# A change to a kernel

A Trainium2 kernel in Tile for eight cores. Each change is traced through the code before it is run; then its result is given, and at the end why.

## The inputs

From the reference program:

~~~python
kernel_name = 'mk_vit_tower_d1_tok_img256_r4_f01844'
~~~

The reference program's inputs, by name, type and shape, before any split over the cores:

~~~text
x: bfloat16 [128, 64, 64, 3]
L0_tok_fc0_w: bfloat16 [3, 32]
L0_tok_fc0_b: bfloat16 [32]
L0_tok_ln0_g: bfloat16 [32]
L0_tok_ln0_b: bfloat16 [32]
L0_tok_w1r: bfloat16 [4, 32, 32, 12, 12]
L0_tok_w1i: bfloat16 [4, 32, 32, 12, 12]
L0_tok_w2r: bfloat16 [4, 32, 32, 12, 12]
L0_tok_w2i: bfloat16 [4, 32, 32, 12, 12]
L0_tok_conv_w: bfloat16 [4, 32, 32]
L0_tok_conv_b: bfloat16 [4, 32]
L0_tok_ln_g: bfloat16 [4, 32]
L0_tok_ln_b: bfloat16 [4, 32]
L0_tok_fc1_w: bfloat16 [32, 128]
L0_tok_fc1_b: bfloat16 [128]
L0_tok_fc2_w: bfloat16 [128, 64]
L0_tok_fc2_b: bfloat16 [64]
L0_tok_fc3_w: bfloat16 [64, 1]
L0_tok_fc3_b: bfloat16 [1]
L0_attn_Wq: bfloat16 [64, 64]
L0_attn_bq: bfloat16 [64]
L0_attn_Wk: bfloat16 [64, 64]
L0_attn_bk: bfloat16 [64]
L0_attn_Wv: bfloat16 [64, 64]
L0_attn_bv: bfloat16 [64]
L0_attn_Wo: bfloat16 [64, 64]
L0_attn_bo: bfloat16 [64]
L0_ffn_gamma: bfloat16 [64]
L0_ffn_beta: bfloat16 [64]
L0_ffn_Wr: bfloat16 [64, 8]
L0_ffn_br: bfloat16 [8]
L0_ffn_W1: bfloat16 [8, 64, 128]
L0_ffn_b1: bfloat16 [8, 128]
L0_ffn_W2: bfloat16 [8, 128, 64]
L0_ffn_b2: bfloat16 [8, 64]
~~~

## The kernel

This version passes the check below.

~~~python
import numpy as np
import concourse.bass as bass
from concourse import mybir
_N_CORES = 8
dt = mybir.dt
F16, BF, F32, I32 = dt.float16, dt.bfloat16, dt.float32, dt.int32
AF = mybir.ActivationFunctionType
ALU = mybir.AluOpType
AX = mybir.AxisListType
EPS = 1e-5
def input_shard_spec():
    return {"x": (("core_a", "core_b", "hbm"), None, None, None)}
def _consts():
    c = {}
    n = np.arange(64)
    ky = np.arange(12)
    kx = np.r_[np.arange(12), np.arange(52, 64)]
    p = np.arange(128)
    ident = np.eye(128)
    perm = np.zeros((128, 128))
    j = np.arange(128)
    perm[(j % 4) * 32 + j // 4, j] = 1.0
    blk = (p[:, None] // 32 == p[None, :] // 32).astype(float)
    cmat = ident - blk / 32.0
    ang = 2 * np.pi * np.outer(n, ky) / 64
    df1 = np.zeros((2, 64, 2, 2, 12))
    for t in range(2):
        df1[t, :, t, 0] = np.cos(ang) / 8
        df1[t, :, t, 1] = -np.sin(ang) / 8
    df1 = df1.reshape(128, 48)
    an2 = 2 * np.pi * np.outer(n, kx) / 64
    co, si = np.cos(an2) / 64, np.sin(an2) / 64
    d2r = np.zeros((2, 64, 24, 3, 2))
    d2i = np.zeros((2, 64, 24, 3, 2))
    for t in range(2):
        for v, (a, b) in enumerate(((si, -co), (co, si), (-si, co))):
            d2r[t, :, :, v, t] = a
            d2i[t, :, :, v, t] = b
    co, si = np.cos(an2).T, np.sin(an2).T
    i1r = np.zeros((2, 24, 2, 2, 64))
    i1i = np.zeros((2, 24, 2, 2, 64))
    for t in range(2):
        i1r[t, :, 0, t], i1r[t, :, 1, t] = co, -si
        i1i[t, :, 0, t], i1i[t, :, 1, t] = si, co
    wt = np.where(ky == 0, 1.0, 2.0)[:, None] / 8
    i2 = np.zeros((2, 64, 4, 64))
    for q in range(4):
        i2[0, q * 12:q * 12 + 12, q] = np.cos(ang).T * wt
        i2[1, q * 12:q * 12 + 12, q] = -np.sin(ang).T * wt
    pack = np.zeros((128, 0))
    off = {}
    def put(name, a):
        nonlocal pack
        b = np.zeros((128, a.shape[1]))
        b[:a.shape[0]] = a
        off[name] = (pack.shape[1], a.shape[1])
        pack = np.concatenate([pack, b], 1)
    put("id", ident)
    put("perm", perm)
    put("cmat", cmat)
    put("bd", blk)
    put("df1", df1)
    put("d2r", d2r.reshape(128, 144))
    put("d2i", d2i.reshape(128, 144))
    put("i1r", i1r.reshape(96, 128))
    put("i1i", i1i.reshape(96, 128))
    put("i2", i2.reshape(128, 256))
    put("cr", np.tile(np.eye(32) - 1 / 32, (1, 4)))
    put("w0m", (p[:, None] // 4 == np.arange(32)[None]).astype(float))
    put("mk", (p[:, None] % 4 == np.arange(4)[None]).astype(float))
    c["f16"] = pack.astype(np.float16)
    c["off"] = off
    e = np.zeros((128, 516))
    e[p, 4 * p + 3] = 1.0
    ind = np.zeros((128, 4))
    ind[p, p // 32] = 1 / 32
    import ml_dtypes
    c["bf"] = np.concatenate([e, ind], 1).astype(ml_dtypes.bfloat16)
    c["f32"] = np.eye(128, dtype=np.float32)
    return c
def kernel(tc, ins, outs):
    from contextlib import ExitStack
    with ExitStack() as es:
        _body(es, tc, ins, outs)
def _body(es, tc, ins, outs):
    nc = tc.nc
    sb = lambda name, bufs=1: es.enter_context(tc.sbuf_pool(name=name, bufs=bufs))
    cons = sb("cons")
    yhp = sb("yhp")
    work = sb("work")
    psM = es.enter_context(tc.psum_pool(name="psM", bufs=3))
    psV = es.enter_context(tc.psum_pool(name="psV", bufs=1))
    drp = es.enter_context(tc.tile_pool(name="drp", bufs=1, space=bass.MemoryType.DRAM))
    act, dve, pool, pe, sp = nc.scalar, nc.vector, nc.gpsimd, nc.tensor, nc.sync
    C = _consts()
    d16 = nc.inline_tensor(C["f16"], name="kc16")
    dbf = nc.inline_tensor(C["bf"], name="kcbf")
    d32 = nc.inline_tensor(C["f32"], name="kc32")
    c16 = cons.tile(list(C["f16"].shape), F16, name="c16")
    cbf = cons.tile(list(C["bf"].shape), BF, name="cbf")
    id32 = cons.tile([128, 128], F32, name="id32")
    def newton(pfx, v, shape, out, tags=None):
        x = work.tile(shape, F32, name="x", tag=tags[0] if tags else pfx + "x")
        t = work.tile(shape, F32, name="t", tag=tags[1] if tags else pfx + "t")
        dve.tensor_scalar(out=t[:].bitcast(I32), in0=v.bitcast(I32), scalar1=1, scalar2=None, op0=ALU.logical_shift_right)
        dve.tensor_scalar(out=x[:].bitcast(I32), in0=t[:].bitcast(I32), scalar1=-1.0, scalar2=float(0x5F3759DF),
                          op0=ALU.mult, op1=ALU.add)
        for it in range(2):
            dve.tensor_tensor(out=t[:], in0=x[:], in1=x[:], op=ALU.mult)
            dve.scalar_tensor_tensor(out=t[:], in0=t[:], scalar=-0.5, in1=v, op0=ALU.mult, op1=ALU.mult)
            dve.scalar_tensor_tensor(out=(out if it == 1 else x[:]), in0=t[:], scalar=1.5, in1=x[:], op0=ALU.add, op1=ALU.mult)
    def rsqrt3(pfx, v, shape, out):
        x = work.tile(shape, F32, name="x", tag=pfx + "x")
        t = work.tile(shape, F32, name="t", tag=pfx + "t")
        dve.tensor_scalar(out=t[:].bitcast(I32), in0=v.bitcast(I32), scalar1=1, scalar2=None, op0=ALU.logical_shift_right)
        dve.tensor_scalar(out=x[:].bitcast(I32), in0=t[:].bitcast(I32), scalar1=-1.0, scalar2=float(0x5F3759DF),
                          op0=ALU.mult, op1=ALU.add)
        dve.tensor_tensor(out=t[:], in0=x[:], in1=x[:], op=ALU.mult)
        dve.tensor_tensor(out=t[:], in0=t[:], in1=v, op=ALU.mult)
        dve.scalar_tensor_tensor(out=t[:], in0=t[:], scalar=-10 / 3, in1=t[:], op0=ALU.add, op1=ALU.mult)
        dve.scalar_tensor_tensor(out=out, in0=t[:], scalar=5.0, in1=x[:], op0=ALU.add, op1=ALU.mult)
    Rn = [None]
    X = work.tile([128, 8, 192], BF, name="X", tag="P0")
    xv = ins["x"].rearrange("(h bb tb b) y x c -> h b bb tb y (x c)", h=2, bb=2, tb=2, b=2)
    def load_x(h, tb, q_):
        for bb in range(2):
            i = h * 4 + bb * 2
            q_.dma_start(out=X[tb * 64:tb * 64 + 64, i:i + 2, :], in_=xv[h, :, bb, tb].rearrange("b y f -> y b f"))
    wb = work.tile([128, 5, 32], BF, name="wb", tag="wb")
    for i, (nm, k) in enumerate((("fc0_w", 3), ("fc0_b", 1), ("ln0_g", 1))):
        o = (0, 3, 4)[i]
        src = ins["L0_tok_" + nm]
        src = src[:, :] if k == 3 else src[:].unsqueeze(0)
        sp.dma_start(out=wb[:, o:o + k, :], in_=src.unsqueeze(0).to_broadcast([128, k, 32]))
    load_x(0, 0, sp)
    load_x(0, 1, act)
    sp.dma_start(out=cbf[:], in_=dbf[:, :])
    act.dma_start(out=c16[:], in_=d16[:, :])
    load_x(1, 0, sp)
    load_x(1, 1, act)
    K = lambda n: c16[:, C["off"][n][0]:C["off"][n][0] + C["off"][n][1]]
    ind = cbf[:, 516:520]
    Wt = cons.tile([128, 2, 36, 2, 128], BF, name="Wt")
    def load_raw(l, oh, q_):
        raw = work.tile([128, 16, 12, 12], BF, name="raw", tag="raw")
        for s in range(2):
            for ci, nm in enumerate("ri"):
                r0 = (s * 2 + ci) * 32
                q_.dma_start(out=raw[r0:r0 + 32].rearrange("i o x y -> i (o x y)"),
                             in_=ins[f"L0_tok_w{s + 1}{nm}"][l, :, oh * 16:oh * 16 + 16].rearrange("i o x y -> i (o x y)"))
        return raw
    def load_w(l, raw=None):
        for oh in range(2):
            if raw is None or oh:
                raw = load_raw(l, oh, sp)
                yield
            if oh == 0:
                Rr = work.tile([128, 4, 36, 32], BF, name="Rr", tag="Rr")
                Rn[0] = Rr
            for q in range(4):
                pool.tensor_copy(Rr[:, q, :, oh * 16:oh * 16 + 16].rearrange("p (a x) o -> p a x o", a=3),
                                 raw[:].rearrange("p o x (a q) -> p q a x o", q=4)[:, q])
                if q % 2:
                    yield
    def scatter_w(Rr, part):
        for q, s in ((part // 2, part % 2),):
            for ci in range(2):
                r0 = (s * 2 + ci) * 32
                sp.dma_start(out=Wt[q * 32:q * 32 + 32, s, :, ci, q * 32:q * 32 + 32], in_=Rr[r0:r0 + 32, q])
    raw0 = load_raw(0, 0, pool)
    pool.memset(Wt[:, 0].rearrange("p b c d -> p (b c d)").bitcast(I32), 0)
    dve.memset(Wt[:, 1].rearrange("p b c d -> p (b c d)").bitcast(I32), 0)
    VR = work.tile([26, 128], BF, name="VR")
    dve.memset(VR[0:1], 0.0)
    def vrow(r, v, k, rep, q_):
        q_.dma_start(out=VR[r:r + k, :].rearrange("k (r f) -> k r f", r=rep),
                     in_=v.unsqueeze(1).to_broadcast([k, rep, 128 // rep]))
    vrow(1, ins["L0_tok_ln0_b"][:].unsqueeze(0), 1, 4, sp)
    vrow(2, ins["L0_tok_ln_g"][:, :], 4, 4, act)
    vrow(6, ins["L0_tok_ln_b"][:, :], 4, 4, sp)
    vrow(22, ins["L0_tok_conv_b"][:, :], 4, 4, sp)
    vrow(10, ins["L0_tok_fc1_b"][:].unsqueeze(0), 1, 1, sp)
    vrow(11, ins["L0_ffn_b1"][:, :], 8, 1, sp)
    vrow(19, ins["L0_tok_fc2_b"][:].unsqueeze(0), 1, 2, sp)
    vrow(20, ins["L0_attn_bq"][:].unsqueeze(0), 1, 2, sp)
    vrow(21, ins["L0_attn_bk"][:].unsqueeze(0), 1, 2, sp)
    cw4 = work.tile([32, 4, 4, 32], BF, name="cw4", tag="Bt0")
    for q in range(4):
        sp.dma_start(out=cw4[:, :, q, :], in_=ins["L0_tok_conv_w"].rearrange("l o c -> o l c"))
    wc = work.tile([128, 4, 32], F32, name="wc", tag="xc")
    mu = work.tile([128, 4], F32, name="mu")
    dve.tensor_reduce(out=mu[:], in_=wb[:, 0:4], axis=AX.X, op=ALU.add)
    dve.tensor_scalar(out=mu[:], in0=mu[:], scalar1=1 / 32, scalar2=None, op0=ALU.mult)
    dve.tensor_tensor(out=wc[:], in0=wb[:, 0:4], in1=mu[:].unsqueeze(2).to_broadcast([128, 4, 32]), op=ALU.subtract)
    GG = work.tile([128, 4, 4, 32], F32, name="GG", tag="ty")
    dve.tensor_tensor(out=GG[:], in0=wc[:].unsqueeze(1).to_broadcast([128, 4, 4, 32]),
                      in1=wc[:].unsqueeze(2).to_broadcast([128, 4, 4, 32]), op=ALU.mult)
    Gd = work.tile([128, 4, 4], F32, name="Gd")
    Go = work.tile([128, 4, 4], F32, name="Go")
    dve.tensor_reduce(out=Gd[:], in_=GG[:], axis=AX.X, op=ALU.add)
    dve.tensor_scalar(out=Go[:], in0=Gd[:], scalar1=2 / 32, scalar2=None, op0=ALU.mult)
    dve.tensor_scalar(out=Gd[:], in0=Gd[:], scalar1=1 / 32, scalar2=None, op0=ALU.mult)
    dve.tensor_scalar(out=Gd[:, 3, 3:4], in0=Gd[:, 3, 3:4], scalar1=EPS, scalar2=None, op0=ALU.add)
    Xn = work.tile([128, 8, 4, 64], F16, name="Xn", tag="P1")
    def norm0(h):
        x = [X[:, h * 4:h * 4 + 4, c::3] for c in range(3)]
        u = [work.tile([128, 4, 64], F32, name=f"u{i}", tag=t) for i, t in enumerate(("Bt1", "A0", "A1"))]
        d = lambda i, j: Gd[:, i, j:j + 1]
        o = lambda i, j: Go[:, i, j:j + 1]
        for i in range(3):
            dve.tensor_scalar(out=u[i][:], in0=x[i], scalar1=d(i, i), scalar2=o(i, 3), op0=ALU.mult, op1=ALU.add)
            for j in range(i + 1, 3):
                dve.scalar_tensor_tensor(out=u[i][:], in0=x[j], scalar=o(i, j), in1=u[i][:], op0=ALU.mult, op1=ALU.add)
            dve.tensor_tensor(out=u[i][:], in0=u[i][:], in1=x[i], op=ALU.mult)
        dve.tensor_tensor(out=u[0][:], in0=u[0][:], in1=u[1][:], op=ALU.add)
        dve.scalar_tensor_tensor(out=u[0][:], in0=u[2][:], scalar=d(3, 3), in1=u[0][:], op0=ALU.add, op1=ALU.add)
        r = Xn[:, h * 4:h * 4 + 4, 3, :]
        newton("n0", u[0][:], [128, 4, 64], r, ("M0", "M1"))
        for c in range(3):
            dve.tensor_tensor(out=Xn[:, h * 4:h * 4 + 4, c, :], in0=x[c], in1=r, op=ALU.mult)
    norm0(0)
    W0c = work.tile([128, 32], F32, name="W0c")
    dve.tensor_tensor(out=wc[:], in0=wc[:], in1=K("mk").unsqueeze(2).to_broadcast([128, 4, 32]), op=ALU.mult)
    dve.tensor_reduce(out=W0c[:], in_=wc[:].rearrange("p j c -> p c j"), axis=AX.X, op=ALU.add)
    dve.tensor_tensor(out=W0c[:], in0=W0c[:], in1=wb[:, 4, :], op=ALU.mult)
    W0e = work.tile([128, 32, 32], F16, name="W0e", tag="ty")
    dve.tensor_tensor(out=W0e[:], in0=W0c[:].unsqueeze(1).to_broadcast([128, 32, 32]),
                      in1=K("w0m").unsqueeze(2).to_broadcast([128, 32, 32]), op=ALU.mult)
    xT = work.tile([128, 2, 2, 4, 2, 64], F16, name="xT", tag="H1")
    def x_t(h):
        for yh in range(2):
            ps = psM.tile([128, 512], F32, name="psx", tag=f"m{h}")
            for tb in range(2):
                for c in range(4):
                    o = 4 * (tb * 64 + yh * 32) + 3 - c
                    pe.matmul(ps[:, tb * 256:tb * 256 + 256], lhsT=cbf[:, o:o + 128], rhs=Xn[:, h * 4:h * 4 + 4, c, :],
                              start=(c == 0 and tb == 0), stop=(c == 3 and tb == 1))
            act.copy(out=xT[:, yh, h].rearrange("p i t x -> p t i x"),
                     in_=ps[:].rearrange("p (t a b) -> p t a b", t=2, b=64))
    x_t(0)
    VC = cons.tile([128, 26], F32, name="VC")
    CW = cons.tile([128, 4, 128], F16, name="CW")
    cbias = cons.tile([128, 4], F32, name="cbias")
    def prep_small():
        ps = psM.tile([128, 512], F32, name="psv", tag="m1")
        pe.matmul(ps[:, 0:26], lhsT=VR[:], rhs=K("id")[0:26, 0:26], start=True, stop=True)
        dve.tensor_copy(VC[:], ps[:, 0:26])
        dve.tensor_scalar(out=VC[:, 2:6], in0=VC[:, 2:6], scalar1=0.375, scalar2=None, op0=ALU.mult)
        ps = psM.tile([128, 512], F32, name="psc", tag="m1")
        for l in range(4):
            pe.matmul(ps[:, l * 128:l * 128 + 128], lhsT=cw4[:, l].rearrange("o q c -> o (q c)"), rhs=K("cr")[0:32, :],
                      start=True, stop=True)
        dve.tensor_tensor(out=CW[:], in0=ps[:].rearrange("p (l f) -> p l f", l=4),
                          in1=K("bd").unsqueeze(1).to_broadcast([128, 4, 128]), op=ALU.mult)
        dve.tensor_scalar(out=cbias[:], in0=VC[:, 22:26], scalar1=8.0, scalar2=None, op0=ALU.mult)
    F1W = cons.tile([128, 128], F16, name="F1W")
    f1b = cons.tile([128, 1], F32, name="f1b")
    f2w = cons.tile([128, 64], BF, name="f2w")
    f3w = cons.tile([128, 2], BF, name="f3w")
    f3b = cons.tile([128, 1], BF, name="f3b")
    AW = cons.tile([128, 4, 128], BF, name="AW")
    rows = cons.tile([128, 4, 64], BF, name="rows")
    brr = cons.tile([128, 8], BF, name="brr")
    W1 = cons.tile([128, 8, 128], BF, name="W1")
    W2 = cons.tile([128, 8, 64], BF, name="W2")
    b2r = cons.tile([1, 512], BF, name="b2r")
    WrF = cons.tile([128, 16], F32, name="WrF")
    one64 = cons.tile([128, 64], F32, name="one64")
    one1 = cons.tile([1, 128], BF, name="one1")
    def prep_tail():
        sp.dma_start(out=id32[:], in_=d32[:, :])
        f1w = work.tile([128, 128], BF, name="f1w", tag="tQT")
        for q in range(4):
            sp.dma_start(out=f1w[q * 32:q * 32 + 32, :], in_=ins["L0_tok_fc1_w"][:, :])
        sp.dma_start(out=f2w[:], in_=ins["L0_tok_fc2_w"][:, :])
        pool.memset(f3w[:], 0.0)
        for q in range(2):
            sp.dma_start(out=f3w[q * 64:q * 64 + 64, q:q + 1], in_=ins["L0_tok_fc3_w"][:, :])
        sp.dma_start(out=f3b[:], in_=ins["L0_tok_fc3_b"][:].unsqueeze(0).to_broadcast([128, 1]))
        yield
        BD = work.tile([128, 4, 128], BF, name="BD", tag="ty")
        pool.memset(BD[:], 0.0)
        for i, nm in enumerate(("Wq", "Wk", "Wv", "Wo")):
            for t in range(2):
                sp.dma_start(out=BD[t * 64:t * 64 + 64, i, t * 64:t * 64 + 64], in_=ins["L0_attn_" + nm][:, :])
            yield
        for i, nm in enumerate(("L0_attn_bv", "L0_attn_bo", "L0_ffn_gamma", "L0_ffn_beta")):
            sp.dma_start(out=rows[:, i, :], in_=ins[nm][:].unsqueeze(0).to_broadcast([128, 64]))
        yield
        sp.dma_start(out=brr[:], in_=ins["L0_ffn_br"][:].unsqueeze(0).to_broadcast([128, 8]))
        for t in range(2):
            sp.dma_start(out=W1[t * 64:t * 64 + 64], in_=ins["L0_ffn_W1"].rearrange("e d h -> d e h"))
        yield
        sp.dma_start(out=W2[:], in_=ins["L0_ffn_W2"].rearrange("e h d -> h e d"))
        sp.dma_start(out=b2r[:], in_=ins["L0_ffn_b2"].rearrange("e d -> (e d)").unsqueeze(0))
        WrB = work.tile([128, 16], BF, name="WrB")
        pool.memset(WrB[:], 0.0)
        for t in range(2):
            sp.dma_start(out=WrB[t * 64:t * 64 + 64, t * 8:t * 8 + 8], in_=ins["L0_ffn_Wr"][:, :])
        yield
        dve.tensor_scalar(out=F1W[:], in0=f1w[:], scalar1=VC[:, 5:6], scalar2=None, op0=ALU.mult)
        b3c = work.tile([32, 1], BF, name="b3c")
        dve.tensor_copy(b3c[:], VC[0:32, 9:10])
        ps = psM.tile([128, 512], F32, name="psb", tag="m1")
        pe.matmul(ps[:, 0:1], lhsT=f1w[0:32, :], rhs=b3c[:], start=True, stop=True)
        dve.tensor_tensor(out=f1b[:], in0=ps[:, 0:1], in1=VC[:, 10:11], op=ALU.add)
        yield
        idb = work.tile([128, 128], BF, name="idb", tag="tKT")
        dve.tensor_copy(idb[:], K("id"))
        ps = psM.tile([128, 512], BF, name="psw", tag="m1")
        for i in range(4):
            pe.transpose(ps[:, i * 128:i * 128 + 128], BD[:, i], idb[:])
        dve.tensor_copy(AW[:].rearrange("p a b -> p (a b)"), ps[:])
        dve.tensor_copy(WrF[:], WrB[:])
        pool.memset(one64[:], 1.0)
        pool.memset(one1[:], 1.0)
        yield
    YH = [yhp.tile([128, 8192], F16, name=f"yh{h}") for h in range(2)]
    CP = [cons.tile([96, 64, 32], F16, name=f"cp{h}") for h in range(2)]
    for h in range(2):
        pool.memset(CP[h][:, 48:64, :], 0.0)
    Hs = [None, None]
    def y_mm(hf, l, qd, t, k2, ps):
        H = Hs[hf]
        if l >= 0:
            c0 = qd * 4096 + t * 1024 + k2 * 512
            pe.matmul(ps[:], lhsT=CW[:, l, :], rhs=YH[hf][:, c0:c0 + 512], start=True, stop=False)
        for k in range(2):
            yp = t * 4 + k2 * 2 + k
            o = ps[:, k * 256:k * 256 + 256]
            if l < 0:
                pe.matmul(o, lhsT=W0e[:, yp % 8 * 4:yp % 8 * 4 + 4, :].rearrange("p a b -> p (a b)"),
                          rhs=xT[:, yp // 8, hf, qd * 2:qd * 2 + 2, :, :].rearrange("p a b c -> p (a b c)"), start=(k == 0), stop=(k == 1))
            else:
                r = qd * 64 + yp * 4
                pe.matmul(o, lhsT=H[:, r:r + 4, :].rearrange("p a b -> p (a b)"), rhs=K("i2"), start=False, stop=(k == 1))
    def y_quarter(hf, l, qd, vp):
        yh = YH[hf]
        for t in range(4):
            for k2 in range(2):
                ps = psM.tile([128, 512], F32, name="psy", tag=f"m{hf}")
                y_mm(hf, l, qd, t, k2, ps)
                c0 = qd * 4096 + t * 1024 + k2 * 512
                if l < 0:
                    act.activation(out=yh[:, c0:c0 + 512], in_=ps[:], func=AF.Identity, bias=VC[:, 1:2], scale=1.0)
                else:
                    act.copy(out=yh[:, c0:c0 + 512], in_=ps[:])
                yield
            if l < 0:
                continue
            sq = work.tile([128, 1024], BF, name="sq", tag=f"sq{hf}", bufs=2)
            s0 = qd * 4096 + t * 1024
            dve.tensor_tensor(out=sq[:], in0=yh[:, s0:s0 + 1024], in1=yh[:, s0:s0 + 1024],
                                                            op=ALU.mult)
            for k in range(8):
                ch = t * 8 + k
                pe.matmul(vp[:, qd * 128 + ch:qd * 128 + 128:32], lhsT=sq[:, k * 128:k * 128 + 128], rhs=ind,
                          start=(ch == 0), stop=(ch == 31))
            yield
    def r_chain(hf, qd, vp):
        v = work.tile([128, 128], F32, name="v", tag=f"v{hf}")
        dve.tensor_scalar(out=v[:], in0=vp[:, qd * 128:qd * 128 + 128], scalar1=EPS, scalar2=None, op0=ALU.add)
        r16 = work.tile([128, 4, 32], F16, name="r16", tag=f"r16{hf}", bufs=2)
        rsqrt3(f"n{hf}", v[:], [128, 128], r16[:].rearrange("p a b -> p (a b)"))
        return r16
    def norm_act(hf, l, qd, t2, r16):
        c0 = qd * 4096 + t2 * 2048
        yh = YH[hf]
        rx = work.tile([128, 4, 32, 16], F16, name="rx", tag=f"rx{hf}", bufs=2)
        dve.tensor_copy(rx[:], r16[:, :, t2 * 16:t2 * 16 + 16].unsqueeze(2).to_broadcast([128, 4, 32, 16]))
        rv = rx[:].rearrange("p a c k -> p (a c) k")
        for u in range(2):
            pt = psM.tile([128, 1024], F16, name="prb", tag=f"m{hf}")
            for k in range(8):
                pe.transpose(pt[:, k * 128:k * 128 + 128], rv[:, :, u * 8 + k], K("id"))
            yv = yh[:, c0 + u * 1024:c0 + u * 1024 + 1024]
            dve.tensor_tensor(out=yv, in0=yv, in1=pt[:], op=ALU.mult)
        if l < 3:
            yv = yh[:, c0:c0 + 2048]
            act.activation(out=yv, in_=yv, func=AF.Gelu, scale=VC[:, 2 + l:3 + l], bias=VC[:, 6 + l:7 + l])
    def layer(hf, l):
        if l < 0:
            st = {}
            yield from y_quarter(hf, l, 0, None)
            yield from fwd(hf, 0, st)
            yield from y_quarter(hf, l, 1, None)
            yield from fwd(hf, 1, st)
            yield from inv(hf, 0, st)
            return
        vp = psV.tile([128, 256], F32, name="vp", tag=f"v{hf}")
        yield from y_quarter(hf, l, 0, vp)
        r0 = r_chain(hf, 0, vp)
        yield
        yield from y_quarter(hf, l, 1, vp)
        norm_act(hf, l, 0, 0, r0)
        yield
        r1 = r_chain(hf, 1, vp)
        yield
        norm_act(hf, l, 0, 1, r0)
        yield
        if l == 3:
            for t2 in range(2):
                norm_act(hf, l, 1, t2, r1)
                yield
            return
        st = {}
        f0, f1 = fwd(hf, 0, st), fwd(hf, 1, st)
        for k in range(4):
            next(f0)
            yield
        norm_act(hf, l, 1, 0, r1)
        yield
        for k in range(3):
            next(f0)
            yield
        norm_act(hf, l, 1, 1, r1)
        yield
        yield from f0
        yield from f1
        yield from inv(hf, l + 1, st)
    def fwd(hf, bb, st):
        yh = YH[hf]
        if bb == 0:
            st["B"] = work.tile([128, 3, 72, 8], F16, name="Bt", tag=f"Bt{hf}")
        Bt = st["B"]
        P = work.tile([128, 32, 2, 64], F16, name="P", tag=f"P{hf}")
        for yb in range(2):
            for b in range(2):
                pt = psM.tile([128, 1024], F16, name="ptt", tag=f"m{hf}")
                for k in range(8):
                    c0 = bb * 4096 + (yb * 8 + k) * 256 + b * 128
                    pe.transpose(pt[:, k * 128:k * 128 + 128], yh[:, c0:c0 + 128], K("perm"))
                dve.tensor_copy(
                    P[:, :, b, yb * 32:yb * 32 + 32].rearrange("p c (k q) -> p k c q", q=4),
                    pt[:].rearrange("p (k c q) -> p k c q", k=8, q=4))
                yield
        A = work.tile([128, 48, 32], F16, name="A", tag=f"A{hf}")
        for cg in range(4):
            ps = psM.tile([128, 512], F32, name="pf1", tag=f"m{hf}")
            for c in range(8):
                pe.matmul(ps[:, c * 48:c * 48 + 48], lhsT=P[:, cg * 8 + c].rearrange("p a b -> p (a b)"),
                          rhs=K("df1"), start=(c == 0), stop=(c == 7))
            dve.tensor_copy(A[:, :, cg * 8:cg * 8 + 8], ps[:, 0:384].rearrange("p (c j) -> p j c", j=48))
            yield
        for tb in range(2):
            ps = psM.tile([128, 512], F32, name="pf2", tag=f"m{hf}")
            for a in range(3):
                for ri, kn in enumerate(("d2r", "d2i")):
                    j0 = tb * 24 + ri * 12 + a * 4
                    pe.matmul(ps[:, a * 144:a * 144 + 144], lhsT=A[:, j0:j0 + 4, :].rearrange("p a b -> p (a b)"),
                              rhs=K(kn), start=(a == 0 and ri == 0), stop=(a == 2 and ri == 1))
            b0 = tb * 2 + bb
            act.copy(out=Bt[:, :, :, b0::4],
                     in_=ps[:, 0:432].rearrange("p (a k b) -> p a k b", a=3, b=2))
            yield
    def inv(hf, l, st):
        Bt = st["B"]
        M = work.tile([128, 3, 8, 48], F16, name="M", tag=f"M{hf}")
        for a in range(3):
            ps = psM.tile([128, 512], F32, name="pmx", tag=f"m{hf}")
            for kx in range(24):
                s, x = kx // 12, kx % 12
                bv = Bt[:, a, kx * 3:kx * 3 + 3, :].rearrange("p v b -> p (v b)")
                pe.matmul(ps[:, kx * 16:kx * 16 + 16], lhsT=Wt[:, s, a * 12 + x, 0, :], rhs=bv[:, 8:24],
                          start=(kx == 0), stop=False)
                pe.matmul(ps[:, kx * 16:kx * 16 + 16], lhsT=Wt[:, s, a * 12 + x, 1, :], rhs=bv[:, 0:16],
                          start=False, stop=(kx == 23))
            act.copy(out=M[:, a], in_=ps[:, 0:384].rearrange("p (k b) -> p b k", b=8))
            yield
        dve.tensor_scalar(out=M[0:32, 0, :, 0:1], in0=M[0:32, 0, :, 0:1], scalar1=cbias[0:32, l:l + 1], scalar2=None, op0=ALU.add)
        cp = CP[hf]
        for a in range(3):
            ps = psM.tile([128, 512], F32, name="pt2", tag=f"m{hf}")
            for g in range(4):
                pe.matmul(ps[0:96, g * 128:g * 128 + 128], lhsT=M[:, a, g * 2:g * 2 + 2, :].rearrange("p a b -> p (a b)"),
                          rhs=K("cmat"), start=(g == 0), stop=(g == 3))
            dve.tensor_copy(cp[:, 0:48, :].rearrange("p (g k) o -> p g k o", g=4)[:, :, a * 4:a * 4 + 4, :],
                            ps[0:96, :].rearrange("p (g k o) -> p g k o", g=4, k=4))
            yield
        H = work.tile([128, 128, 32], F16, name="H", tag=f"H{hf}")
        Hs[hf] = H
        for og in range(8):
            ps = psM.tile([128, 512], F32, name="pi1", tag=f"m{hf}")
            for o in range(4):
                for ri, kn in enumerate(("i1r", "i1i")):
                    pe.matmul(ps[ri * 64:ri * 64 + 64, o * 128:o * 128 + 128], lhsT=cp[:, :, og * 4 + o],
                              rhs=K(kn)[0:96, :], start=(o == 0), stop=(o == 3))
            if og % 4:
                act.copy(out=H[:, :, og * 4:og * 4 + 4], in_=ps[:].rearrange("p (o y) -> p y o", o=4))
            else:
                dve.tensor_copy(H[:, :, og * 4:og * 4 + 4], ps[:].rearrange("p (o y) -> p y o", o=4))
            if hf == 1 and l < 3:
                scatter_w(Rn[0], og)
            yield
    def head(hf, bb):
        yh = YH[hf]
        hT = cons.tile([128, 2, 64], F32, name=f"hT{hf}{bb}")
        hTs[hf][bb] = hT
        G1 = [None, None]
        def fc1(g, q):
            if q == 0:
                G1[g % 2] = work.tile([128, 4, 512], F16, name="G1", tag=("raw", "Rr")[g % 2])
            ps = psM.tile([128, 512], F32, name="pfc1", tag=f"m{hf}")
            c0 = bb * 4096 + g * 512
            pe.matmul(ps[:], lhsT=F1W[q * 32:q * 32 + 32, :], rhs=yh[q * 32:q * 32 + 32, c0:c0 + 512], start=True, stop=True)
            act.activation(out=G1[g % 2][:, q, :], in_=ps[:], func=AF.Gelu, bias=f1b[:], scale=1.0)
        def fc2(g, pr, G2):
            ps = psM.tile([128, 512], F32, name="pfc2", tag=f"m{hf}")
            for k in range(2):
                pe.matmul(ps[k * 64:k * 64 + 64, :], lhsT=f2w[:], rhs=G1[g % 2][:, pr * 2 + k, :], start=True, stop=True)
            act.activation(out=G2[:, pr, :], in_=ps[:], func=AF.Gelu, bias=VC[:, 19:20], scale=1.0)
        for g in range(9):
            if g:
                G2 = work.tile([128, 2, 512], F16, name="G2", tag="G2", bufs=2)
            for pr in range(2):
                if g < 8:
                    fc1(g, pr * 2)
                    fc1(g, pr * 2 + 1)
                if g:
                    fc2(g - 1, pr, G2)
            if g:
                p3 = psV.tile([128, 16], F32, name="pfc3", tag=f"v{hf}")
                for pr in range(2):
                    for yl in range(2):
                        for b in range(2):
                            o = b * 8 + yl * 4 + pr * 2
                            s = yl * 256 + b * 128
                            pe.matmul(p3[:, o:o + 2], lhsT=G2[:, pr, s:s + 128], rhs=f3w[:], start=(pr + yl + b == 0),
                                      stop=(pr + yl + b == 3))
                dve.tensor_scalar(out=hT[:, :, g * 8 - 8:g * 8], in0=p3[:, 0:16].rearrange("p (a b) -> p a b", a=2),
                                  scalar1=f3b[:], scalar2=None, op0=ALU.add)
            yield
    wt = lambda shape, dty, nm, tag=None: work.tile(shape, dty, name=nm, tag="t" + (tag or nm))
    bc = lambda a, n=64: a.unsqueeze(2).to_broadcast([128, 2, n])
    row = lambda i: rows[:, i, :].unsqueeze(1).to_broadcast([128, 2, 64])
    def stats(xin):
        s = wt([128, 2], F32, "s")
        xc = wt([128, 2, 64], F32, "xc")
        sq = wt([128, 2, 64], F32, "sq")
        vv = wt([128, 2], F32, "vv")
        dve.tensor_reduce(out=s[:], in_=xin, axis=AX.X, op=ALU.add)
        dve.tensor_scalar(out=s[:], in0=s[:], scalar1=1 / 64, scalar2=None, op0=ALU.mult)
        dve.tensor_tensor(out=xc[:], in0=xin, in1=bc(s[:]), op=ALU.subtract)
        dve.tensor_tensor(out=sq[:], in0=xc[:], in1=xc[:], op=ALU.mult)
        dve.tensor_reduce(out=vv[:], in_=sq[:], axis=AX.X, op=ALU.add)
        dve.tensor_scalar(out=vv[:], in0=vv[:], scalar1=1 / 64, scalar2=None, op0=ALU.mult)
        return xc, vv
    eps2 = cons.tile([128, 2], F32, name="eps2")
    pool.memset(eps2[:, 0:1], EPS)
    pool.memset(eps2[:, 1:2], EPS * EPS)
    dum = cons.tile([128, 4], F32, name="dum")
    def warm(i, dep, func):
        act.activation(out=dum[:, i:i + 1], in_=dep, func=func, scale=0.0)
    def rstd(vv, eps, out, dep, last):
        if last:
            act.activation(out=out[:], in_=vv[:], func=AF.Sqrt, bias=eps2[:, 0:1] if eps == EPS else eps2[:, 1:2], scale=1.0)
            dve.reciprocal(out=out[:], in_=out[:])
        else:
            dve.tensor_scalar(out=vv[:], in0=vv[:], scalar1=eps, scalar2=None, op0=ALU.add)
            newton("tn", vv[:], [128, 2], out[:])
    def tail(hf, qb):
        last = (hf, qb) == (1, 1)
        pss = lambda nm, dty=F32, n=512: psM.tile([128, n], dty, name=nm, tag="m0")
        hT = hTs[hf][qb]
        f2 = lambda a: a.rearrange("p a b -> p (a b)")
        xr = wt([128, 2, 64], F32, "xr")
        ps = pss("pa0")
        pe.transpose(ps[:, 0:128], f2(hT[:]), id32[:])
        dve.tensor_copy(f2(xr[:]), ps[:, 0:128])
        xc, vv = stats(xr[:])
        rr = wt([128, 2], F32, "rr")
        rstd(vv, EPS, rr, hT[:, 1, 63:64], last)
        xn = wt([128, 2, 64], F16, "xn")
        dve.tensor_tensor(out=xn[:], in0=xc[:], in1=bc(rr[:]), op=ALU.mult)
        pt = pss("pa1", F16, 1024)
        pe.transpose(pt[:, 0:128], f2(xn[:]), K("id"))
        xnT = wt([128, 128], F16, "xnT")
        dve.tensor_copy(xnT[:], pt[:, 0:128])
        if last:
            warm(0, hT[:, 1, 63:64], AF.Sqrt)
        yield
        QT = wt([128, 128], F32, "QT")
        KT = wt([128, 128], F32, "KT")
        ps = pss("pa2")
        for i in range(2):
            pe.matmul(ps[:, i * 128:i * 128 + 128], lhsT=AW[:, i], rhs=xnT[:], start=(i == 0), stop=(i == 1))
        dve.tensor_scalar(out=QT[:], in0=ps[:, 0:128], scalar1=VC[:, 20:21], scalar2=None, op0=ALU.add)
        dve.tensor_scalar(out=KT[:], in0=ps[:, 128:256], scalar1=VC[:, 21:22], scalar2=None, op0=ALU.add)
        Q2 = wt([128, 128], F32, "Q2")
        K2 = wt([128, 128], F32, "K2")
        Qm = wt([128, 128], F32, "Qm")
        pool.tensor_tensor(out=Q2[:], in0=QT[:], in1=QT[:], op=ALU.mult)
        dve.tensor_tensor(out=K2[:], in0=KT[:], in1=KT[:], op=ALU.mult)
        dve.tensor_scalar(out=Qm[:], in0=QT[:], scalar1=-2.0, scalar2=None, op0=ALU.mult)
        V2 = wt([128, 2, 64], F16, "V2")
        S = wt([128, 2, 64], F32, "S")
        for tb in range(2):
            r = slice(tb * 64, tb * 64 + 64)
            pv = pss("pav")
            pS = pss("pas")
            for b in range(2):
                cs = slice(b * 64, b * 64 + 64)
                pe.matmul(pv[r, cs], lhsT=xnT[r, cs], rhs=AW[r, 2, tb * 64:tb * 64 + 64], start=(b == 0), stop=(b == 1))
                o = pS[b * 64:b * 64 + 64, 0:64]
                pe.matmul(o, lhsT=Qm[r, cs], rhs=KT[r, cs], start=True, stop=False)
                pe.matmul(o, lhsT=one64[r, :], rhs=K2[r, cs], start=False, stop=False)
                pe.matmul(o, lhsT=Q2[r, cs], rhs=one64[r, :], start=False, stop=True)
            dve.tensor_scalar(out=S[:, tb, :], in0=pS[:, 0:64], scalar1=1e-30, scalar2=None, op0=ALU.max)
            dve.tensor_tensor(out=V2[r], in0=pv[r, 0:128].rearrange("p (a b) -> p a b", a=2),
                              in1=rows[r, 0, :].unsqueeze(1).to_broadcast([64, 2, 64]), op=ALU.add)
            yield
        mn = wt([128, 2], F32, "mn")
        rs = wt([128, 2, 64], F32, "rs")
        if last:
            act.activation(out=S[:], in_=S[:], func=AF.Sqrt)
            warm(1, S[:, 1, 63:64], AF.Exp)
        else:
            newton("td", S[:], [128, 2, 64], rs[:])
            dve.tensor_tensor(out=S[:], in0=S[:], in1=rs[:], op=ALU.mult)
        dve.tensor_reduce(out=mn[:], in_=S[:], axis=AX.X, op=ALU.min)
        Pn = wt([128, 2, 64], F16, "Pn")
        dve.tensor_tensor(out=S[:], in0=S[:], in1=bc(mn[:]), op=ALU.subtract)
        if last:
            act.activation(out=Pn[:], in_=S[:], func=AF.Exp, scale=-0.125)
            warm(2, Pn[:, 1, 63:64], AF.Sqrt)
        else:
            act.activation(out=S[:], in_=S[:], func=AF.Tanh, scale=0.0625)
            yield
            dve.tensor_scalar(out=rs[:], in0=S[:], scalar1=1.0, scalar2=None, op0=ALU.add)
            dve.reciprocal(out=rs[:], in_=rs[:])
            dve.tensor_scalar(out=Pn[:], in0=rs[:], scalar1=2.0, scalar2=-1.0, op0=ALU.mult, op1=ALU.add)
        pt = pss("pa3", F16, 1024)
        pe.transpose(pt[:, 0:128], f2(Pn[:]), K("id"))
        PT = wt([128, 128], F16, "PT")
        dve.tensor_copy(PT[:], pt[:, 0:128])
        sm = wt([128, 2], F32, "sm")
        dve.tensor_reduce(out=sm[:], in_=Pn[:], axis=AX.X, op=ALU.add)
        dve.reciprocal(out=sm[:], in_=sm[:])
        yield
        aT = wt([128, 128], F16, "aT")
        for tb in range(2):
            r = slice(tb * 64, tb * 64 + 64)
            pa = pss("pa4")
            for b in range(2):
                cs = slice(b * 64, b * 64 + 64)
                pe.matmul(pa[r, cs], lhsT=V2[r, b, :], rhs=PT[r, cs], start=(b == 0), stop=(b == 1))
            dve.tensor_copy(aT[r, :], pa[r, 0:128])
        ps = pss("pa5")
        pe.matmul(ps[:, 0:128], lhsT=aT[:], rhs=AW[:, 3], start=True, stop=True)
        h2 = wt([128, 2, 64], F32, "h2")
        dve.tensor_tensor(out=xr[:], in0=xr[:], in1=row(1), op=ALU.add)
        dve.tensor_tensor(out=h2[:], in0=ps[:, 0:128].rearrange("p (a b) -> p a b", a=2), in1=bc(sm[:]), op=ALU.mult)
        dve.tensor_tensor(out=h2[:], in0=h2[:], in1=xr[:], op=ALU.add)
        yield
        xc, vv = stats(h2[:])
        r2 = wt([128, 2], F32, "r2")
        dve.tensor_scalar(out=vv[:], in0=vv[:], scalar1=1 + EPS, scalar2=None, op0=ALU.mult)
        rstd(vv, EPS * EPS, r2, None, last)
        if last:
            warm(3, r2[:, 1:2], AF.Gelu)
        yield
        u16 = wt([128, 2, 128], F16, "u16")
        pool.memset(u16[:], 0.0)
        un = wt([128, 2, 64], F32, "un")
        dve.tensor_tensor(out=un[:], in0=xc[:], in1=bc(r2[:]), op=ALU.mult)
        dve.tensor_tensor(out=un[:], in0=un[:], in1=row(2), op=ALU.mult)
        dve.tensor_tensor(out=un[:], in0=un[:], in1=row(3), op=ALU.add)
        ps = pss("pm0")
        pe.transpose(ps[:, 0:128], f2(un[:]), id32[:])
        uT = wt([128, 128], F32, "uT")
        for tb in range(2):
            r = slice(tb * 64, tb * 64 + 64)
            dve.tensor_copy(u16[r, tb, :], ps[r, 0:128])
        dve.tensor_copy(uT[:], ps[:, 0:128])
        yield
        ps1 = pss("pm1")
        pe.matmul(ps1[:, 0:16], lhsT=uT[:], rhs=WrF[:], start=True, stop=True)
        he = work.tile([128, 8, 256], F16, name="he", tag=f"H{hf}")
        for e in range(8):
            ps = pss("pm2")
            pe.matmul(ps[:, 0:256], lhsT=W1[:, e, :], rhs=f2(u16[:]), start=True, stop=True)
            act.activation(out=he[:, e], in_=ps[:, 0:256], func=AF.Gelu, bias=VC[:, 11 + e:12 + e], scale=1.0)
            if e == 0:
                lg = wt([128, 2, 8], F32, "lg")
                dve.tensor_tensor(out=lg[:], in0=ps1[:, 0:16].rearrange("p (a b) -> p a b", a=2),
                                  in1=brr[:].unsqueeze(1).to_broadcast([128, 2, 8]), op=ALU.add)
                m1 = wt([128, 2], F32, "m1")
                l2 = wt([128, 2, 8], F32, "lg2")
                sel = wt([128, 2, 8], F32, "sel")
                dve.tensor_reduce(out=m1[:], in_=lg[:], axis=AX.X, op=ALU.max)
                dve.tensor_tensor(out=lg[:], in0=lg[:], in1=bc(m1[:], 8), op=ALU.subtract)
                dve.tensor_scalar(out=l2[:], in0=lg[:], scalar1=0.0, scalar2=-3e38, op0=ALU.is_ge, op1=ALU.mult)
                dve.tensor_tensor(out=l2[:], in0=l2[:], in1=lg[:], op=ALU.add)
                m2 = wt([128, 2], F32, "m2")
                dve.tensor_reduce(out=m2[:], in_=l2[:], axis=AX.X, op=ALU.max)
                dve.tensor_tensor(out=sel[:], in0=lg[:], in1=bc(m2[:], 8), op=ALU.is_ge)
                act.activation(out=lg[:], in_=lg[:], func=AF.Tanh, scale=0.5)
                dve.tensor_scalar(out=lg[:], in0=lg[:], scalar1=-1.0, scalar2=1.0, op0=ALU.mult, op1=ALU.add)
                dve.reciprocal(out=lg[:], in_=lg[:])
                dve.tensor_scalar(out=lg[:], in0=lg[:], scalar1=2.0, scalar2=-1.0, op0=ALU.mult, op1=ALU.add)
                dve.tensor_tensor(out=sel[:], in0=sel[:], in1=lg[:], op=ALU.mult)
                dve.tensor_reduce(out=m1[:], in_=sel[:], axis=AX.X, op=ALU.add)
                dve.reciprocal(out=m1[:], in_=m1[:])
                dve.tensor_tensor(out=sel[:], in0=sel[:], in1=bc(m1[:], 8), op=ALU.mult)
            if e % 2:
                yield
        ob = wt([128, 2, 64], BF, "ob")
        for tb in range(2):
            ps = pss("pm3")
            pe.matmul(ps[:], lhsT=one1[:], rhs=b2r[:], start=True, stop=False)
            for e in range(8):
                pe.matmul(ps[:, e * 64:e * 64 + 64], lhsT=he[:, e, tb * 128:tb * 128 + 128], rhs=W2[:, e, :], start=False,
                          stop=(e == 7))
            ty = work.tile([128, 8, 64], F32, name="ty", tag="ty")
            dve.tensor_tensor(out=ty[:], in0=ps[:].rearrange("p (e d) -> p e d", e=8),
                              in1=sel[:, tb, :].unsqueeze(2).to_broadcast([128, 8, 64]), op=ALU.mult)
            tr = work.tile([128, 64], F32, name="tr", tag="tr")
            dve.tensor_reduce(out=tr[:], in_=ty[:].rearrange("p e d -> p d e"), axis=AX.X, op=ALU.add)
            dve.tensor_tensor(out=ob[:, tb, :], in0=tr[:], in1=h2[:, tb, :], op=ALU.add)
            yield
        every = cons.tile([128, 8, 128], BF, name=f"every{hf}{qb}")
        with tc.collective(replica_groups=[list(range(8))], shared_outs=[every[:]], sems=1) as cc:
            (recv,) = cc.sems
            cc.remote_dma_broadcast_einops(every[:], f2(ob[:]), remote_sem=recv, repeat="R p f -> S p R f")
            cc.wait_inc(recv, 16, acquire=[every[:]])
        ov = outs[0].rearrange("(r h bb tb b) y x -> h bb tb (b y) r x", r=8, h=2, bb=2, tb=2)
        for tb in range(2):
            (sp, act if (hf, qb) == (1, 1) else sp)[tb].dma_start(
                out=ov[hf, qb, tb], in_=every[:, :, tb * 64:tb * 64 + 64])
    hTs = [[None, None], [None, None]]
    def merge(*gens):
        gens = [[g, n, 0.0] for g, n in gens]
        while gens:
            gens.sort(key=lambda t: t[2] / t[1])
            try:
                next(gens[0][0])
                gens[0][2] += 1
            except StopIteration:
                gens.pop(0)
                continue
            yield
    def along(main, *aux):
        n = 0
        aux = [[g, w, 0] for g, w in aux]
        for _ in main[0]:
            n += 1
            for a in aux:
                while a[2] * main[1] < n * a[1]:
                    next(a[0], None)
                    a[2] += 1
            yield
        for a in aux:
            for _ in a[0]:
                pass
    def chain(hf):
        for l in range(-1, 4):
            gens = [(layer(hf, l), 8)]
            if hf == 1 and l < 2:
                gens.append((load_w(l + 2), 1.2))
            if hf == 1 and l == 0:
                gens.append((prep_tail(), 1))
            yield from along(*gens)
        yield from head(hf, 0)
        yield from merge((head(hf, 1), 1), (tail(hf, 0), 2))
        yield from tail(hf, 1)
    for _ in load_w(0, raw=raw0):
        pass
    for part in range(8):
        scatter_w(Rn[0], part)
    prep_small()
    norm0(1)
    x_t(1)
    g0, g1 = chain(0), chain(1)
    for _ in range(32):
        next(g0)
    for _ in merge((g0, 1), (g1, 1)):
        pass
~~~

## The check

Each version is built for the chip and then run in the instruction-level simulator with its race detector on. The run must end, and the outputs must be finite and agree with the reference within bounds. A version can fail by a data race, a semaphore race, a deadlock, NaN or inf, wrong values, a read of memory that it has not written, or a refusal by the build. The simulator fills memory that was never written with NaN and refuses most reads of bytes that still belong to an earlier tile. Tile gives a tile its slot at its first write; tiles of one tag take their slots in the order in which the code first writes them, while other ready work may be reordered; a deadlock over slots is found when the kernel is built. The race detector takes semaphore waits and drains, with what follows from them, as order. Queue order serves between TensorE's matmuls and transposes, except in the row-tile case below; on another engine it does not order a compute instruction's write after an earlier compute instruction's read, whatever the distance. It also counts as data races, when nothing orders them, two engines on one PSUM bank and 32-partition quadrant, reads included; two matmuls from different row tiles of one tiling mode into one bank and quadrant; and two Pool instructions in which different Q7 cores both read or both write the same 16 partitions, the cores being counted from each operand's start partition. A wait on an engine's compute instruction covers its earlier compute instructions. Most reads of SBUF or PSUM bytes last written under another tensor's name are refused, padding included.

## Change 1, to the kernel above

~~~diff
--- before.py
+++ after.py
@@ -320,6 +320,11 @@
     for h in range(2):
         pool.memset(CP[h][:, 48:64, :], 0.0)
     Hs = [None, None]
+    def evac(on_act, out, in_):
+        if on_act:
+            act.copy(out=out, in_=in_)
+        else:
+            dve.tensor_copy(out, in_)
     def y_mm(hf, l, qd, t, k2, ps):
         H = Hs[hf]
         if l >= 0:
@@ -344,7 +349,7 @@
                 if l < 0:
                     act.activation(out=yh[:, c0:c0 + 512], in_=ps[:], func=AF.Identity, bias=VC[:, 1:2], scale=1.0)
                 else:
-                    act.copy(out=yh[:, c0:c0 + 512], in_=ps[:])
+                    evac(hf == 0 or l < 3 or k2 == 0, yh[:, c0:c0 + 512], ps[:])
                 yield
             if l < 0:
                 continue
@@ -382,9 +387,9 @@
         if l < 0:
             st = {}
             yield from y_quarter(hf, l, 0, None)
-            yield from fwd(hf, 0, st)
+            yield from fwd(hf, 0, st, 0)
             yield from y_quarter(hf, l, 1, None)
-            yield from fwd(hf, 1, st)
+            yield from fwd(hf, 1, st, 0)
             yield from inv(hf, 0, st)
             return
         vp = psV.tile([128, 256], F32, name="vp", tag=f"v{hf}")
@@ -404,7 +409,7 @@
                 yield
             return
         st = {}
-        f0, f1 = fwd(hf, 0, st), fwd(hf, 1, st)
+        f0, f1 = fwd(hf, 0, st, l + 1), fwd(hf, 1, st, l + 1)
         for k in range(4):
             next(f0)
             yield
@@ -418,7 +423,8 @@
         yield from f0
         yield from f1
         yield from inv(hf, l + 1, st)
-    def fwd(hf, bb, st):
+    def fwd(hf, bb, st, l):
+        late = hf == 1 and l == 3
         yh = YH[hf]
         if bb == 0:
             st["B"] = work.tile([128, 3, 72, 8], F16, name="Bt", tag=f"Bt{hf}")
@@ -440,7 +446,7 @@
             for c in range(8):
                 pe.matmul(ps[:, c * 48:c * 48 + 48], lhsT=P[:, cg * 8 + c].rearrange("p a b -> p (a b)"),
                           rhs=K("df1"), start=(c == 0), stop=(c == 7))
-            dve.tensor_copy(A[:, :, cg * 8:cg * 8 + 8], ps[:, 0:384].rearrange("p (c j) -> p j c", j=48))
+            evac(cg % 2 and not late, A[:, :, cg * 8:cg * 8 + 8], ps[:, 0:384].rearrange("p (c j) -> p j c", j=48))
             yield
         for tb in range(2):
             ps = psM.tile([128, 512], F32, name="pf2", tag=f"m{hf}")
@@ -450,11 +456,11 @@
                     pe.matmul(ps[:, a * 144:a * 144 + 144], lhsT=A[:, j0:j0 + 4, :].rearrange("p a b -> p (a b)"),
                               rhs=K(kn), start=(a == 0 and ri == 0), stop=(a == 2 and ri == 1))
             b0 = tb * 2 + bb
-            act.copy(out=Bt[:, :, :, b0::4],
-                     in_=ps[:, 0:432].rearrange("p (a k b) -> p a k b", a=3, b=2))
+            evac(not late, Bt[:, :, :, b0::4], ps[:, 0:432].rearrange("p (a k b) -> p a k b", a=3, b=2))
             yield
     def inv(hf, l, st):
         Bt = st["B"]
+        late = hf == 1 and l == 3
         M = work.tile([128, 3, 8, 48], F16, name="M", tag=f"M{hf}")
         for a in range(3):
             ps = psM.tile([128, 512], F32, name="pmx", tag=f"m{hf}")
@@ -465,7 +471,7 @@
                           start=(kx == 0), stop=False)
                 pe.matmul(ps[:, kx * 16:kx * 16 + 16], lhsT=Wt[:, s, a * 12 + x, 1, :], rhs=bv[:, 0:16],
                           start=False, stop=(kx == 23))
-            act.copy(out=M[:, a], in_=ps[:, 0:384].rearrange("p (k b) -> p b k", b=8))
+            evac(not late, M[:, a], ps[:, 0:384].rearrange("p (k b) -> p b k", b=8))
             yield
         dve.tensor_scalar(out=M[0:32, 0, :, 0:1], in0=M[0:32, 0, :, 0:1], scalar1=cbias[0:32, l:l + 1], scalar2=None, op0=ALU.add)
         cp = CP[hf]
@@ -474,8 +480,8 @@
             for g in range(4):
                 pe.matmul(ps[0:96, g * 128:g * 128 + 128], lhsT=M[:, a, g * 2:g * 2 + 2, :].rearrange("p a b -> p (a b)"),
                           rhs=K("cmat"), start=(g == 0), stop=(g == 3))
-            dve.tensor_copy(cp[:, 0:48, :].rearrange("p (g k) o -> p g k o", g=4)[:, :, a * 4:a * 4 + 4, :],
-                            ps[0:96, :].rearrange("p (g k o) -> p g k o", g=4, k=4))
+            evac(not late and a != 1, cp[:, 0:48, :].rearrange("p (g k) o -> p g k o", g=4)[:, :, a * 4:a * 4 + 4, :],
+                 ps[0:96, :].rearrange("p (g k o) -> p g k o", g=4, k=4))
             yield
         H = work.tile([128, 128, 32], F16, name="H", tag=f"H{hf}")
         Hs[hf] = H
@@ -485,7 +491,7 @@
                 for ri, kn in enumerate(("i1r", "i1i")):
                     pe.matmul(ps[ri * 64:ri * 64 + 64, o * 128:o * 128 + 128], lhsT=cp[:, :, og * 4 + o],
                               rhs=K(kn)[0:96, :], start=(o == 0), stop=(o == 3))
-            if og % 4:
+            if og % 4 and not (late and og % 2):
                 act.copy(out=H[:, :, og * 4:og * 4 + 4], in_=ps[:].rearrange("p (o y) -> p y o", o=4))
             else:
                 dve.tensor_copy(H[:, :, og * 4:og * 4 + 4], ps[:].rearrange("p (o y) -> p y o", o=4))
@@ -513,13 +519,15 @@
             if g:
                 G2 = work.tile([128, 2, 512], F16, name="G2", tag="G2", bufs=2)
             for pr in range(2):
-                if g < 8:
-                    fc1(g, pr * 2)
-                    fc1(g, pr * 2 + 1)
+                for k in range(2):
+                    if g < 8:
+                        fc1(g, pr * 2 + k)
+                        yield
                 if g:
                     fc2(g - 1, pr, G2)
+                    yield
             if g:
-                p3 = psV.tile([128, 16], F32, name="pfc3", tag=f"v{hf}")
+                p3 = psM.tile([128, 16], F32, name="pfc3", tag=f"m{hf}")
                 for pr in range(2):
                     for yl in range(2):
                         for b in range(2):
@@ -560,7 +568,8 @@
             newton("tn", vv[:], [128, 2], out[:])
     def tail(hf, qb):
         last = (hf, qb) == (1, 1)
-        pss = lambda nm, dty=F32, n=512: psM.tile([128, n], dty, name=nm, tag="m0")
+        pss = lambda nm, dty=F32, n=512: (psM.tile([128, n], dty, name=nm, tag="m0") if hf else
+                                           psV.tile([128, n], dty, name=nm, tag="v0"))
         hT = hTs[hf][qb]
         f2 = lambda a: a.rearrange("p a b -> p (a b)")
         xr = wt([128, 2, 64], F32, "xr")
@@ -761,7 +770,7 @@
                 gens.append((prep_tail(), 1))
             yield from along(*gens)
         yield from head(hf, 0)
-        yield from merge((head(hf, 1), 1), (tail(hf, 0), 2))
+        yield from merge((head(hf, 1), 3), (tail(hf, 0), 1))
         yield from tail(hf, 1)
     for _ in load_w(0, raw=raw0):
         pass
~~~

### Trace

**Step 1. The hunks in order.**
- `evac(on_act, out, in_)` is new: a PSUM evacuation on ScalarE or VectorE.
- `y_quarter`: for `hf == 1`, `l == 3`, `k2 == 1`, the copy into `yh` moves to VectorE. PSUM tag `m1`.
- `fwd` gains an index `l`, passed by its calls in `layer`; `late` is `hf == 1 and l == 3`.
- `fwd`: the A copies with odd `cg` move to ScalarE unless late; the Bt copies move to VectorE when late.
- `inv`: the M copies move when late; the `cp` copies with a = 0 and 2 move to ScalarE unless late; the H copies with odd `og` move to VectorE when late.
- `head`: a `yield` after every `fc1` and every `fc2`; `pfc3` goes from `psV` tag `v{hf}` to `psM` tag `m{hf}`.
- `tail`: for `hf == 0`, `pss` draws from `psV` tag `v0` (one slot) instead of `m0` (three).
- `chain`: the merge weights of `head(hf, 1)` and `tail(hf, 0)` go from 1:2 to 3:1.

**Step 2. `evac` operands.** Could a moved copy be illegal? Every source is an fp32 PSUM tile and every destination is fp16 SBUF. The PSUM page of the Trainium skill lets both VectorE and ScalarE read PSUM. The access patterns are unchanged, with partitions in dim 0. `on_act` is a Python bool or int. Each tile has one evacuating instruction, so no two engines meet in its bank through these hunks.

**Step 3. `fwd` index.** The calls are `fwd(hf, 0, st, 0)` for layer -1 and `l + 1` otherwise. For l = 3 `layer` returns before `fwd`, so the largest index is 3. `inv(hf, l + 1, st)` computes the same `late`. No name is read before it is bound.

**Step 4. PSUM space.** `psM` has tags `m0` and `m1` with 3 slots each, and `psV` has `v0` and `v1` with one each: 8 banks. `[128, 512]` F32 and `[128, 1024]` F16 are each 2 KiB. No tag is added, so the total stays at 8.

**Step 5. One slot for `tail(0, *)`.** `pv = pss("pav")` and `pS = pss("pas")` are open together on `v0`. Is that a cycle? The code writes pv (b=0), pS, then pv (b=1), and reads pS before pv. The second pv matmul and the V2 add need nothing from pS, and other ready work may be reordered. So pv can finish, release its slot and let pS in. `ps1` against `pm2` is alike: the `lg` add needs only `ps1` and `brr`, so `ps1` can be released before the first `pm2`. Neither pair is a cycle by itself.

**Step 6. Yield counts, before the change.** `head` yielded once per g, 9 times. `tail` (not last) yields 1+2+1+1+1+1+1+4+2 = 14 times. Let T be the count at which chain 0 enters `head(0, 0)`. `for _ in range(32): next(g0)` puts chain 1 exactly 32 behind, because `along` yields only for its main generator and the layers yield equally for both halves; the outer merge then alternates one for one. The old chain 0 ran head(0,0) in T..T+9 and the merge in T+9..T+32 (9+14 = 23). Chain 1 entered head(1,0) at T+32, so the two halves' heads did not overlap in code order.

**Step 7. Yield counts, after.** For g=0: four `fc1` yields and the loop-end yield, 5. For g=1..7: four, two and one, 7 each, 49. For g=8: two and one, 3. The head has 57 yields. Head(0,0) is T..T+57, and head(1,0) starts at T+32, inside it. Which buffers do the heads of the two halves share? `G1[g % 2] = work.tile([128, 4, 512], F16, name="G1", tag=("raw", "Rr")[g % 2])`: pool `work` has bufs=1 and the tag does not name `hf`. Both halves use one slot of `raw` for even g and one of `Rr` for odd g.

**Step 8. Order of first writes on `raw` and `Rr`.** Head 0's g=k starts at T+5+7(k-1): g=4 at T+26, g=5 at T+33, g=6 at T+40, g=7 at T+47. Head 1's g=0 starts at T+32, g=1 at T+37, g=2 at T+44. With (half, g):
- `raw`: (0,4) at T+26, (1,0) at T+32, (0,6) at T+40.
- `Rr`: (0,5) at T+33, (1,1) at T+37, (0,7) at T+47.

The gaps are several counts wide, so an off-by-one in the alternation does not change these orders.

**Step 9. When is a G1 released?** G1(h,g) is last read by `fc2(g, 1, G2)`, which the code emits in iteration g+1. Can that `fc2` run ahead of the `fc1` calls of iteration g+1? Data allows it, but the PSUM slots do not. On `m{hf}` with 3 slots, the first writes go fc1(g+1,0), fc1(g+1,1), fc2(g,0), fc1(g+1,2), fc1(g+1,3), fc2(g,1). If G1(h,g+1) has no slot, the Gelu evacuations of fc1(g+1,·) cannot write. fc1(g+1,0) and fc1(g+1,1) hold two banks; fc2(g,0) passes through the third; fc1(g+1,2) then holds it. fc1(g+1,3) finds none, and fc2(g,1) comes behind it. So G1(h,g) is released only after G1(h,g+1) has its slot.

**Step 10. Closing the loop.**
- (0,4) releases `raw`, since (0,5) gets `Rr` from (0,3). Then (1,0) takes `raw`.
- (1,0) is released only after (1,1) has `Rr`.
- (1,1) needs (0,5) to leave `Rr`.
- (0,5) is released only after (0,6) has `raw`.
- (0,6) comes behind (1,0) on `raw` and needs its release.

That is a cycle: (1,0) → (1,1) → (0,5) → (0,6) → (1,0). Reordering other ready work does not break it, because every edge is a slot order or a full PSUM tag. Finding: a deadlock over slots.

**Step 11. Remaining places.** The `t*` tags of `tail` are also shared between halves. The new merge is 57+14 = 71 counts: tail(0,1) runs about T+128..T+142, while tail(1,0), one step in four from T+89, lasts to about T+145. tail(0,1) then overtakes it: its tb=0 `ty` comes near T+140 and tail(1,0)'s tb=1 `ty` near T+141, while `sel` of tail(0,1) waits for tail(1,0)'s last read of its own. That is a likely second cycle, but it hangs on single counts. `pfc3` on `m{hf}` adds pressure without a cycle of its own.

**Step 12. Weighing.** The engine moves are legal and ordered through tile dependencies. The finer yields in `head` interleave two halves over single-slot G1 tags, and the cycle of step 10 stands on every schedule that keeps first writes in code order. It would be met while the kernel is built, before any value exists. The forecast is a deadlock.

Verdict before the run: it deadlocks (chance of passing: 4 in 100).

### Result

The version deadlocked.

~~~text
concourse.bass_interp.DeadlockException: Deadlock detected!
Tile u16_7581 (needed by I-7582, InstMemset from kernel.py::672) is waiting for a slot of tag 'tu16' of pool 'work' (bufs=1); all of that tag's slots are held by u16_7117.
Tile G1_6568 (needed by I-6571, InstActivation from kernel.py::512) is waiting for a slot of tag 'Rr' of pool 'work' (bufs=1); all of that tag's slots are held by G1_6547.
Tile G1_6597 (needed by I-6600, InstActivation from kernel.py::512) is waiting for a slot of tag 'raw' of pool 'work' (bufs=1); all of that tag's slots are held by G1_6539.
Tile pfc1_6604 (needed by I-6605, InstMatmult from kernel.py::511) is waiting for a slot of tag 'm1' of pool 'psM' (bufs=3); all of that tag's slots are held by pfc1_6569, pfc1_6579, pfc1_6601.
Tile pfc1_6631 (needed by I-6632, InstMatmult from kernel.py::511) is waiting for a slot of tag 'm0' of pool 'psM' (bufs=3); all of that tag's slots are held by pfc1_6598, pfc1_6607, pfc1_6628.
If the tiles on a line above must be live at the same time, raise bufs= for their tag or give some of them another tag.
Core 0, ins I-6606, InstActivation from kernel.py::512 deadlocked waiting for instruction I-6605, InstMatmult from kernel.py::511 to complete in instruction I-6606
Core 0, ins I-6615, InstMatmult from kernel.py::516 deadlocked waiting for instruction I-6605, InstMatmult from kernel.py::511 to start in instruction I-6615
Core 0, ins I-6616, InstMatmult from kernel.py::516 deadlocked waiting for instruction I-6615, InstMatmult from kernel.py::516 to start in instruction I-6616
Core 0, ins I-6616, InstMatmult from kernel.py::516 deadlocked waiting for instruction I-6605, InstMatmult from kernel.py::511 to start in instruction I-6616
Core 0, ins I-6617, InstActivation from kernel.py::517 deadlocked waiting for instruction I-6616, InstMatmult from kernel.py::516 to complete in instruction I-6617
[cut]
~~~

## Trying a fix

Step 10 found it: G1_6568, (1,1), wants `Rr` held by G1_6547, (0,5); G1_6597, (0,6), wants `raw` held by G1_6539, (1,0). G1 needs tags per half, taken from dead slots. Step 11's overtaking tail on `ty` and `sel` also needs a faster tail(1,0).

~~~diff
--- before.py
+++ after.py
@@ -506,5 +506,5 @@
         def fc1(g, q):
             if q == 0:
-                G1[g % 2] = work.tile([128, 4, 512], F16, name="G1", tag=("raw", "Rr")[g % 2])
+                G1[g % 2] = work.tile([128, 4, 512], F16, name="G1", tag=(f"P{hf}", ("raw", "Rr")[hf])[g % 2])
             ps = psM.tile([128, 512], F32, name="pfc1", tag=f"m{hf}")
             c0 = bb * 4096 + g * 512
@@ -771,5 +771,5 @@
             yield from along(*gens)
         yield from head(hf, 0)
-        yield from merge((head(hf, 1), 3), (tail(hf, 0), 1))
+        yield from merge((head(hf, 1), 2), (tail(hf, 0), 1))
         yield from tail(hf, 1)
     for _ in load_w(0, raw=raw0):
~~~

No G1 slot is shared between halves; 4096 bytes fit in P's 8192, raw's 4608 and Rr's 9216, so space stays. P's last reads precede layer 3. At 2:1 tail(1,0) takes its fourteenth step near T+130, while tail(0,1) starts at T+128 and stays behind it on every shared tag. G2's two slots suffice for two heads. The remaining risk is the single `v0` slot under pv with pS and ps1 with pm2, which relies on reordering. Chance of passing: 77 in 100.

The patched version passed the check.

The check passes, so nothing now deadlocks; the patched version was not run on a chip. The patch cures the fault at no added space. It gives up the 3:1 pacing of the merge. No run tested the G1 hunk without the weight hunk, so the `ty` and `sel` cycle stays unproven. "also needs a faster tail(1,0)" is too strong: letting tail(0,1) wait in `chain` until tail(1,0) has ended would also keep their order.

## Why change 1 failed

The deciding rule comes from the check: tiles of one tag take slots in code order of first write. The tag `("raw", "Rr")[g % 2]` omits `hf`, and `work` has one slot for each of these two tags.

Before the change a head was 9 calls, and chain 0 had made the calls of both its heads by T+32, where head(1,0) began, so the halves' first writes never alternated on these tags. The added `yield` lines removed that protection.

On a chip. The build stops while the instructions are being ordered, so no program exists and nothing reaches a chip.

The trace in hindsight. Steps 7 to 10 decided it: the recount gives 57 yields, the printed starts, and the cycle in the message. Step 9's bank count matches the three `pfc1` holders and a blocked fourth on each tag.

The second cycle in step 11 is not shown by the message. In the patched version the n-th call of tail(1,0) is call 3n-1 of the merge, so the 14th, which writes the tb=1 `ty`, falls at T+129, while tail(0,1) is at its start, and tail(1,0) stays ahead on `ty` and `sel`.

Step 5 is borne out by the pass: the patched version still draws `tail(0, *)` from the one slot of `v0`, and it builds. `G2` is shared by the halves too, but its two slots match one live tile per head.

To carry over. When added yields change how two generators interleave, recount where each starts, then list the first writes on every tag that both of them draw from, and check whether anything, such as a full PSUM tag, blocks the reader that would release a slot.
